# Graph network stack: linear, hyperbolic-distance and rank-decayed neighbour layers

A Trainium2 kernel in raw Bass, and a series of changes to it. Each change is traced through the code, then its result is given.

The kernel runs several graph layers over 26 row blocks of 128 nodes, with raw instruction streams on the five engines and semaphores as the only ordering between them. The third layer is a loop of 52 units: the tensor engine's `distances` fills `dist_ps`, the vector engine's `front` reads it, the vector, scalar and gpsimd engines form the gains, and `sums` and `sums_turned` accumulate into `lo`. The fourth layer streams 13 adjacency column blocks through the two buffers `adj4[0]` and `adj4[1]`; `exponents` writes `exp_ps`, the scalar and vector engines turn it into `w_exp`, and `decayed` accumulates into `agg`. The vector engine adds the scaled sum to `base` in `result`, and the sync engine stores `o_buf`. Buffer reuse is governed by counts such as `apart`, `tr_ready`, `exps_made` and `exps_read`.

## The inputs

The reference program's inputs, by name, type and shape:

~~~text
x: float32 [3327, 64]
adj: float32 [3327, 3327]
L0_gnn_W: float32 [128, 64]
L0_gnn_b: float32 [64]
L1_gnn_t: float32 [1]
L1_gnn_B: float32 [64, 64]
L1_gnn_W1: float32 [65, 128]
L1_gnn_b1: float32 [128]
L1_gnn_W2: float32 [128, 64]
L1_gnn_b2: float32 [64]
L2_gnn_weight: float32 [64, 64]
L2_gnn_bias: float32 [64]
L3_gnn_weight: float32 [64, 64]
L3_gnn_bias: float32 [64]
~~~

## The kernel

This version passes the check below. Parts that the changes do not touch are left out, as marked.

~~~python
import concourse.bass as bass
from concourse import mybir
from contextlib import ExitStack
N = 3327
D = 64
HID = 128
P = 128
NB = 26
NP = NB * P
NC = NB // 2
CW = 2 * P
TURNS = 7
KN = 6
NW = D + 1
SPL = 3 * D
EXB = 38
UB = (8, 6)
UO = (0, 8)
UT = (2, 8)
HORIZON = 100
EDGE = 16384.0
MIN_NORM = 1e-15
LN_FLOOR = 2.0 ** -63
TANH_CLIP = 1.0 - 168 * 2.0 ** -24
EPS = 1e-05
L2_EPS = 1e-12
NORM_FLOOR = 2.0 ** -22
def gnn_stack(nc, x, adj_cols, adj_mask, w_self, w_neigh, b0, t1, bt1, w11, b11, w12, b12,
              w_hyp, b_hyp, w_dec, b_dec, out):
    fp32, bf16, i16 = mybir.dt.float32, mybir.dt.bfloat16, mybir.dt.int16
    ALU, ACT = mybir.AluOpType, mybir.ActivationFunctionType
    AX = mybir.AxisListType.X
    ctx = ExitStack()
    with ctx:
        cursor = [(nc.sbuf_base + 63) // 64 * 64]
        def place(name, shape, dt=fp32):
            n = 1
            for s in shape[1:]:
                n *= s
            at = cursor[0]
            cursor[0] = at + (n * mybir.dt.size(dt) + 31) // 32 * 32
            return nc.alloc_sbuf_tensor_at(name, shape, dt, offset=at)
        def sem(name):
            return ctx.enter_context(nc.semaphore(name))
# ... lines 45 to 87 left out
        row_quad = place("row_quad", [P, 2, 4, D])
        featT = place("featT", [D, 2, 4 * P])
        t_quad = place("t_quad", [P, 4, D])
        x2 = place("x2", [P, NB])
        x_b = place("x_b", [P, NB])
        pn = place("pn", [P, 8, NB])
        late = cursor[0]
        assert late <= nc.sbuf_base + 63 + 40000
        parts = nc.alloc_sbuf_tensor_at("parts", [P, NB, TURNS * D], bf16, offset=adj_at)
        assert TURNS <= 8 and late <= adj_at
        UW = [n * P for n in UB]
        gain = [place(f"gain{k}", [P, UW[k % 2]]) for k in range(4)]
        nrm = [place(f"nrm{u}", [P, UW[u]]) for u in range(2)]
        atanh = [place(f"atanh{u}", [P, UW[u]]) for u in range(2)]
        den = place("den", [P, UW[0]])
        dist = [place(f"dist{k}", [P, UW[k]]) for k in range(2)]
        p_dir = [place(f"p_dir{u}", [P, UW[u]]) for u in range(2)]
        p_tr = [place(f"p_tr{u}", [P, 6 * P]) for u in range(2)]
        xrow = place("xrow", [P, EXB, NW])
# ... lines 107 to 125 left out
        lo = ctx.enter_context(nc.psum_tensor("lo", [P, 2048], fp32))
        hi = ctx.enter_context(nc.psum_tensor("hi", [P, 2048], fp32))
# ... lines 128 to 137 left out
        def acc_at(j):
            return j * 72 + j // 7 * 8
# ... lines 140 to 194 left out
        dir_used = sem("dir_used")
        tr_used = sem("tr_used")
        quad_ready = sem("quad_ready")
        quad_turned = sem("quad_turned")
        feat_ready = sem("feat_ready")
        sums_read = sem("sums_read")
        lin_ready = sem("lin_ready")
        lin_read = sem("lin_read")
        x3_ready = sem("x3_ready")
        counts_turned = sem("counts_turned")
        counts_copied = sem("counts_copied")
        nv_ready = sem("nv_ready")
        tanh3_ready = sem("tanh3_ready")
        adj4_loaded = [sem(f"adj4_loaded{k}") for k in range(2)]
        exps_made = [sem(f"exps_made{k}") for k in range(2)]
        exps_read = [sem(f"exps_read{k}") for k in range(2)]
        out_made = sem("out_made")
        out_sent = [sem(f"out_sent{k}") for k in range(2)]
        block = ctx.enter_context(nc.Block())
        class Chain:
            def __init__(self, eng, s):
                self.eng, self.s, self.n, self.base = eng, s, 0, 0
            def __call__(self, ins):
                ins.then_inc(self.s, 1)
                self.n += 1
                self.eng.wait_ge(self.s, self.base + self.n)
            def go(self, ins):
                ins.then_inc(self.s, 1)
                self.n += 1
            def turn(self, start, index, steps):
                self.base, self.n = start + index * steps, 0
        def each_pair(eng, body):
            body(0, 0)
            body(1, 1)
            with eng.Fori(2, NC - 1, 2) as c:
                body(c, 0)
                body(c + 1, 1)
            body(NC - 1, 0)
        UNITS = 4 * NC
        QUADS = [(j, min(4, NB - j)) for j in range(0, NB, 4)]
        NQ = len(QUADS)
        NORMS_AT = NC - NQ
        GROUP = [(j, min(4, NB - j)) for j in range(0, NB, 4)]
        GROUPS = ((len(GROUP) + 1) // 2, len(GROUP) // 2)
        W_SHIFT = 128.0 * HORIZON - EDGE
        def wide(v, n=D):
            return v.unsqueeze(2).broadcast_to([P, v.shape[1], n])
        def pair(t, c):
            return t[:, bass.ds(2 * c, 2)]
        @block.sync
        def _(sp):
            sp.dma_start(x_all[:, :, :], x).then_inc(x_all_loaded, 16)
            for dst, src in ((w0, (w_self, w_neigh, b0)),):
                sp.dma_start(dst[0:D, 0:D], src[0]).then_inc(weights_loaded, 16)
                sp.dma_start(dst[0:D, D:2 * D], src[1]).then_inc(weights_loaded, 16)
                sp.dma_start(dst[D:NW, 0:D], src[2]).then_inc(weights_loaded, 16)
            sp.dma_start(w1u[0:D, 0:D], bt1).then_inc(weights_loaded, 16)
            sp.dma_start(w1h[:, :], w11[0:D, :]).then_inc(weights_loaded, 16)
            sp.dma_start(t_rows[0:1], w11[D:NW, :]).then_inc(weights_loaded, 16)
            sp.dma_start(t_rows[1:2], b11).then_inc(weights_loaded, 16)
            sp.dma_start(t_one[:, :], t1).then_inc(weights_loaded, 16)
            sp.dma_start(w1o[:, :], w12).then_inc(weights_loaded, 16)
            sp.dma_start(w1u[D:NW, D:2 * D], b12).then_inc(weights_loaded, 16)
            for c in range(NC):
                if c >= 3:
                    sp.wait_ge(base_ready, c - 2)
                sp.dma_start(x_in[:, c % 3], pair(x, c)).then_inc(x_in_sem[c % 3], 16)
            sp.wait_ge(h2_ready, NC)
            sp.dma_start(w2h[:, :], w_hyp).then_inc(late_loaded, 16)
            sp.dma_start(b2_all[:, :], b_hyp.broadcast_to([P, D])).then_inc(late_loaded, 16)
            sp.dma_start(w3d[:, :], w_dec).then_inc(late_loaded, 16)
            sp.dma_start(b3_all[:, :], b_dec.broadcast_to([P, D])).then_inc(late_loaded, 16)
            def load_mask(i, r, u, s):
                if not isinstance(s, int) or s >= 1:
                    sp.wait_ge(tr_ready, 2 * (4 * s + 2 * r + u) - 6)
                    sp.wait_ge(dir_ready[u], 2 * s + r - 1)
                at = u * (UW[0] + 6 * P)
                sp.dma_start(mask[u][r][:, :], adj_mask[i, :, at:at + UW[u] + 6 * P]) \
                    .then_inc(mask_loaded[u][r], 16)
            for r in range(2):
                for u in range(2):
                    load_mask(r, r, u, 0)
            with sp.Fori(1, NC) as s:
                for r in range(2):
                    for u in range(2):
                        load_mask(2 * s + r, r, u, s)
            def send(c, q):
                sp.wait_ge(out_made, c + 1)
                sp.dma_start(pair(out, c), o_buf[:, q]).then_inc(out_sent[q], 16)
            each_pair(sp, send)
            sp.wait_ge(out_sent[0], (NC + 1) // 2 * 16)
            sp.wait_ge(out_sent[1], NC // 2 * 16)
        @block.gpsimd
        def _(pool):
            def load_adj(c, q):
                pool.dma_start(adj[:, c], adj_cols[c]).then_inc(adj_loaded[q], 16)
# ... lines 291 to 294 left out
            pool.affine_select(out=ident[:, :], in_=ident[:, :], compare_op=ALU.not_equal, fill=1.0,
                               base=0, pattern=[[-1, P]], channel_multiplier=1).then_inc(consts_made, 1)
            hot = z_spl[:, :, SPL:SPL + NB]
            step(pool.memset(hot, 0.0))
            pool.affine_select(out=hot, in_=hot, compare_op=ALU.not_equal, fill=1.0,
                                    base=0, pattern=[[1, NB], [-1, NB]], channel_multiplier=0).then_inc(consts_made, 1)
            def next_adj(c, q):
                pool.wait_ge(adj_loaded[q], (c // 2) * 16)
                load_adj(c, q)
# ... lines 304 to 329 left out
            pool.affine_select(out=order[:, :], in_=order[:, :], compare_op=ALU.not_equal, fill=EDGE,
                               base=0, pattern=[[-1, P]], channel_multiplier=1).then_inc(late_made, 1)
            step(pool.memset(pick_b[:, :], 0.0))
            step(pool.affine_select(out=pick_b[:, :], in_=pick_b[:, :], compare_op=ALU.is_ge, fill=-1.0,
                                    base=-3, pattern=[[0, P]], channel_multiplier=1))
            pool.affine_select(out=pick_b[:, :], in_=pick_b[:, :], compare_op=ALU.not_equal, fill=1.0,
                               base=-3, pattern=[[0, P]], channel_multiplier=1).then_inc(late_made, 1)
            def split_rows(c):
                pool.wait_ge(h2_ready, c + 1)
                v, rest, got = pair(h2, c), rows[:, :, 0:D], pair(parts, c)
                part = [got[:, :, k * D:(k + 1) * D] for k in range(TURNS)]
                step(pool.tensor_copy(part[5], v))
                step(pool.tensor_tensor(rest, v, part[5], ALU.subtract))
                step(pool.tensor_copy(part[6], rest))
                pool.tensor_tensor(part[4], rest, part[6], ALU.subtract).then_inc(parts_ready, 1)
                pool.wait_ge(parts_ready, c + 1)
            pool.wait_ge(agg_ready, NC + 2)
            for c in range(NC):
                split_rows(c)
            pool.wait_ge(h2_ready, NC)
            pool.tensor_copy(xrow[:, 0:NB, 0:D], h2[:, :, :]).then_inc(xrow_ready, 1)
            pool.tensor_copy(xrow[:, NB:EXB, 0:D], h2[:, 0:EXB - NB, :]).then_inc(xrow_ready, 1)
            def norm(t, k):
                if not isinstance(t, int) or t >= 2:
                    pool.wait_ge(atanh_ready, t - 1)
                pool.wait_ge(inv_ready, t + 1)
                pool.tensor_tensor(nrm[k % 2][:, :], dist[k % 2][:, :], gain[k][:, :], ALU.mult).then_inc(nrm_ready, 1)
            def twice_atanh(t, k):
                u = k % 2
                pool.wait_ge(logs_ready, t + 1)
                pool.tensor_tensor(atanh[u][:, :], atanh[u][:, :], nrm[u][:, :], ALU.subtract) \
                    .then_inc(atanh_ready, 1)
            def masked(s, r):
                t = 4 * s + 2 * r
                pool.wait_ge(gain_ready, t + 1)
                pool.wait_ge(mask_loaded[0][r], 16 * s + 16)
                if not isinstance(t, int) or t >= 2:
                    pool.wait_ge(dir_used, t - 1)
                pool.tensor_tensor(p_dir[0][:, :], gain[2 * r][:, :], mask[0][r][:, 0:UW[0]], ALU.mult) \
                    .then_inc(dir_ready[0], 1)
# ... lines 370 to 380 left out
            def load_adj4(c, q):
                pool.dma_start(adj4[q][:, :], adj_cols[c]).then_inc(adj4_loaded[q], 16)
            load_adj4(0, 0)
            units(0)
            with pool.Fori(1, NC) as s:
                units(s)
            norm(UNITS - 1, 3)
            twice_atanh(UNITS - 2, 2)
            masked(NC - 1, 1)
            twice_atanh(UNITS - 1, 3)
            pool.wait_ge(tr_used, UNITS)
            load_adj4(1, 1)
            step(pool.memset(later[:, :, :], 0.0))
            pool.affine_select(out=later[:, :, :], in_=later[:, :, :], compare_op=ALU.is_ge, fill=-128.0,
                               base=0, pattern=[[1, NB], [0, P]], channel_multiplier=-1).then_inc(late_made, 1)
            def next_adj4(c, q):
                pool.wait_ge(exps_made[0], GROUPS[0] * (c - 1))
                pool.wait_ge(exps_made[1], GROUPS[1] * (c - 1))
                load_adj4(c, q)
            with pool.Fori(2, NC - 1, 2) as c:
                next_adj4(c, 0)
                next_adj4(c + 1, 1)
            next_adj4(NC - 1, 0)
        @block.scalar
        def _(act):
            step = Chain(act, act_step)
            def settled():
                act.wait_ge(x_all_loaded, 16)
            def root(n, dst, src):
                act.wait_ge(var_ready, n + 1)
                act.activation(dst, src, ACT.Sqrt).then_inc(root_ready, 1)
            def deviation(n, dst, src):
                act.wait_ge(var_ready, n + 1)
                act.activation(dst, src, ACT.Sqrt, scale=1.0 / D, bias=EPS).then_inc(root_ready, 1)
            deviation(0, st_all[:, 2, :], st_all[:, 1, :])
            act.wait_ge(bias_ps_ready, 1)
            act.activation(bias11[:, :], one[:, 0:1], ACT.Copy).then_inc(bias_ready, 1)
            def copy_hT(c):
                act.wait_ge(turned, NQ + c + 1)
                act.activation(hT[0:D, :], tp[0:D, 0:CW], ACT.Copy).then_inc(hT_ready, 1)
            for i, (j, n) in enumerate(QUADS):
                act.wait_ge(turned, i + 1)
# ... lines 423 to 426 left out
            for k in range(NC + 1):
# ... lines 428 to 432 left out
                if c >= 0:
                    act.wait_ge(hid_ready, c + 1)
                    act.activation(hidT[:, :], mm[:, 0:CW], ACT.Tanh, bias=bias11[:, :]).then_inc(tanh_ready, 1)
                if k < NC:
                    deviation(2 * k + 2, small[:, 9, :], small[:, 8, :])
                if c >= 0:
                    act.wait_ge(ux_ready, c + 1)
                    if c >= 1:
                        act.wait_ge(base_ready, c)
                    act.activation(ux_in[:, :, :], ux[:, :, 0:2 * D], ACT.Copy).then_inc(ux_copied, 1)
            def copy_parts(c):
                act.wait_ge(parts_ready, c + 1)
                got = pair(parts, c)
                for to, part in ((2, 5), (0, 6)):
                    ins = act.activation(got[:, :, to * D:(to + 2) * D].rearrange("p b (k d) -> p b k d", k=2),
                                         got[:, :, part * D:(part + 1) * D].unsqueeze(2)
                                         .broadcast_to([P, 2, 2, D]), ACT.Copy)
                ins.then_inc(parts_copied, 1)
            for c in range(NC):
                deviation(2 * NC + 1 + c, small[:, 9, :], small[:, 8, :])
                if c >= 4:
                    copy_parts(c - 4)
            for c in range(NC - 4, NC):
                copy_parts(c)
            act.wait_ge(h2_ready, NC)
            def copy_own(c):
                act.wait_ge(parts_turned, c + 1)
                act.activation(pair(own, c).rearrange("p b k n -> p b (k n)"),
                               agg[:, c % 2 * 2:c % 2 * 2 + 2, 0:3 * P], ACT.Copy, scale=-2.0).then_inc(own_copied, 1)
            def copy_far_n(k):
                j, n = QUADS[k]
                act.wait_ge(norms_turned, k + 1)
                act.activation(far_n[:, j * P:(j + n) * P], ux_bank[0:KN, 0:n * P], ACT.Copy) \
                    .then_inc(far_n_copied, 1)
            for c in range(NC):
                copy_own(c)
                if c >= NORMS_AT:
                    copy_far_n(c - NORMS_AT)
            for k in range(0, NQ, 2):
                j, n = QUADS[k]
                act.wait_ge(row_ready, k + 1)
                act.activation(x_b_row[:, j * P:(j + n) * P], agg[:, k % 4, 0:n * P], ACT.Copy) \
                    .then_inc(row_copied[0], 1)
            act.preload_act_table_set("natural_log_exp_and_others")
            def inverse(t, k):
                act.wait_ge(prod_ready, t + 1)
                step(act.activation(gain[k][:, :], gain[k][:, :], ACT.Ln, bias=LN_FLOOR))
                act.activation(gain[k][:, :], gain[k][:, :], ACT.Exp, scale=-0.5).then_inc(inv_ready, 1)
            def logs(t, k):
                u = k % 2
                act.wait_ge(nrm_ready, t + 1)
                step(act.activation(nrm[u][:, :], nrm[u][:, :], ACT.Relu, scale=-1.0, bias=TANH_CLIP))
                if not isinstance(t, int) or t >= 2:
                    act.wait_ge(gain_ready, t - 1)
                act.activation(atanh[u][:, :], nrm[u][:, :], ACT.Ln, scale=-1.0, bias=1.0 + TANH_CLIP)
                act.activation(nrm[u][:, :], nrm[u][:, :], ACT.Ln, bias=1.0 - TANH_CLIP).then_inc(logs_ready, 1)
# ... lines 489 to 506 left out
            def copy_feat(i):
                w = QUADS[i % NQ][1] * P
                act.wait_ge(quad_turned, i + 1)
                if i >= 2:
                    act.wait_ge(lin_ready, i - 1)
                act.activation(featT[:, i % 2, 0:w], (tp, ux_bank)[i % 2][0:D, 0:w], ACT.Copy) \
                    .then_inc(feat_ready, 1)
# ... lines 514 to 522 left out
            def group_weights(c, q, g):
                (j, n), k = GROUP[g], g % 2
                act.wait_ge(exps_made[k], GROUPS[k] * c + g // 2 + 1)
                if g == 0 and (not isinstance(c, int) or c >= 2):
                    act.wait_ge(agg_ready, 2 * NC + c - 1)
                act.activation(w_exp[q][:, j:j + n, :].rearrange("p j n -> p (j n)"),
                               exp_ps[k][:, 0:n * CW], ACT.Relu, bias=W_SHIFT).then_inc(exps_read[k], 1)
            for g in range(len(GROUP)):
                group_weights(0, 0, g)
# ... lines 532 to 534 left out
            def weights(c, q):
                for g in range(0, len(GROUP), 2):
                    group_weights(c, q, g)
# ... lines 538 to 543 left out
        def _(pe):
# ... lines 545 to 548 left out
            def turn_pair(c):
                pe.wait_ge(h_ready, NQ + c + 1)
                pe.wait_ge(hT_ready, NQ + c)
                for b in range(2):
                    ins = pe.matmul(tp[0:D, b * P:(b + 1) * P], t_c[:, b, :], ident[:, :], start=True, stop=True)
                ins.then_inc(turned, 1)
            def turn_first(i):
                pe.wait_ge(h_ready, i + 1)
                if i >= 2:
                    pe.wait_ge(hT_ready, i - 1)
                for m in range(QUADS[i][1]):
                    ins = pe.transpose((tp, ux_bank)[i % 2][0:D, m * P:(m + 1) * P], h_quad[:, i % 2, m, :],
                                       ident[:, :])
                ins.then_inc(turned, 1)
# ... lines 563 to 574 left out
            def gather(c, b, n, terms, width, first=0, last=NB):
                if b == 0 and first == 0 and n >= 2:
                    pe.wait_ge(agg_read, n - 1)
                for j in range(first, last):
                    ins = pe.matmul(agg[:, n % 2 * 2 + b, 0:width],
                                    adj[:, c, j * CW + b * P:j * CW + (b + 1) * P],
                                    terms[:, j, 0:width], start=(j == 0), stop=(j == NB - 1))
                if b == 1 and last == NB:
                    ins.then_inc(agg_ready, 1)
            EARLY = NC - 3
# ... lines 585 to 619 left out
            pe.wait_ge(agg_read, 2 * NC)
            def distances(s, r, u):
                t = 4 * s + 2 * r + u
                if t >= 1:
                    pe.wait_ge(apart, t)
                i = 2 * s + r
                for k, (w, v) in enumerate(((own[:, i, 0, :], far12), (own[:, i, 1, :], far12),
                                            (own[:, i, 2, :], far31), (own_n[:, i * P:(i + 1) * P], far_n))):
                    for at in range(0, UW[u], 512):
                        n = min(512, UW[u] - at)
                        col = s * CW + UO[u] * P + at
                        ins = pe.matmul(dist_ps[:, at:at + n], w, v[:, col:col + n], start=k == 0, stop=k == 3)
                ins.then_inc(dist_ready, 1)
            def turn_norms(k):
                j, n = QUADS[k]
# ... lines 635 to 665 left out
            for k, (j, n) in enumerate(QUADS):
                pe.wait_ge(far_n_copied, k + 1)
                if k >= 4:
                    pe.wait_ge(row_copied[k % 2], (k - 4) // 2 + 1)
                pe.matmul(agg[:, k % 4, 0:n * P], pick_b[:, :], far_n[:, j * P:(j + n) * P],
                          start=True, stop=True).then_inc(row_ready, 1)
            pe.wait_ge(row_copied[0], (NQ + 1) // 2)
            pe.wait_ge(row_copied[1], NQ // 2)
            for b in range(4):
                pe.matmul(agg[:, b, :], zero_row[:, 0:P], zero_row[:, :], start=True, stop=False,
                          skip_group_check=True)
            def turn_gains(s, r, u):
                t = 4 * s + 2 * r + u
                pe.wait_ge(gain_ready, t + 1)
                for h in range(2):
                    if t >= 1:
                        pe.wait_ge(tr_ready, 2 * t - 1 + h)
                    for k in range(3):
                        at = (UT[u] - UO[u] + 3 * h + k) * P
                        ins = pe.transpose(turn_ps[:, h, k * P:(k + 1) * P], gain[2 * r + u][:, at:at + P],
                                           ident[:, :])
                    ins.then_inc(turn_ready, 1)
            def sums(s, r, u):
                pe.wait_ge(dir_ready[u], 2 * s + r + 1)
                for k in range(UB[u]):
                    at = acc_at((2 * s + UO[u] + k) % NB)
                    ins = pe.matmul(lo[:, at:at + NW], p_dir[u][:, k * P:(k + 1) * P],
                                    xrow[:, 2 * s + r, :], start=False, stop=False, skip_group_check=True)
                ins.then_inc(dir_used, 1)
            def sums_turned(s, r, u):
                at = acc_at(2 * s + r)
                for h in range(2):
                    pe.wait_ge(tr_ready, 2 * (4 * s + 2 * r + u) + 1 + h)
                    for k in range(3):
                        m = 3 * h + k
                        ins = pe.matmul(lo[:, at:at + NW], p_tr[u][:, m * P:(m + 1) * P],
                                        xrow[:, 2 * s + UT[u] + m, :], start=False, stop=False,
                                        skip_group_check=True)
                ins.then_inc(tr_used, 1)
            order_of = [(s, r, u) for s in range(NC) for r in range(2) for u in range(2)]
            for t in range(UNITS + 4):
                if t == 3:
                    pe.wait_ge(wrapped, 5)
                if t + 1 < UNITS:
                    distances(*order_of[t + 1])
                if t >= 4:
                    sums(*order_of[t - 4])
                    sums_turned(*order_of[t - 4])
                if 3 <= t < UNITS + 3:
                    turn_gains(*order_of[t - 3])
            pe.wait_ge(late_loaded, 64)
            pe.wait_ge(sums_read, 1)
            for k, (j, n) in enumerate(QUADS):
                if k >= 2:
                    pe.wait_ge(counts_copied, k - 1)
                for m in range(n):
                    ins = pe.matmul(agg[0:NB, k % 2, m * P:(m + 1) * P], counts[:, j + m, :],
                                    ident16[:, :], start=True, stop=True)
                ins.then_inc(counts_turned, 1)
            def turn_quad(i):
                pe.wait_ge(quad_ready, i + 1)
                if i >= 2:
                    pe.wait_ge(feat_ready, i - 1)
                for m in range(QUADS[i % NQ][1]):
                    ins = pe.transpose((tp, ux_bank)[i % 2][0:D, m * P:(m + 1) * P], row_quad[:, i % 2, m, :],
                                       ident[:, :])
                ins.then_inc(quad_turned, 1)
            def linear(i, w):
                pe.wait_ge(feat_ready, i + 1)
                if i >= 2:
                    pe.wait_ge(lin_read, i - 1)
                for m in range(QUADS[i % NQ][1]):
                    ins = pe.matmul((mm, one)[i % 2][:, m * D:(m + 1) * D], featT[:, i % 2, m * P:(m + 1) * P],
                                    w[:, :], start=True, stop=True)
                ins.then_inc(lin_ready, 1)
            def exponents(c, g):
                (j, n), k = GROUP[g], g % 2
                if g >= 2 or c >= 1:
                    pe.wait_ge(exps_read[k], GROUPS[k] * c + g // 2)
                for m in range(n):
                    dst = exp_ps[k][:, m * CW:(m + 1) * CW]
                    pe.matmul(dst, order[:, :], adj4[c % 2][:, (j + m) * CW:(j + m + 1) * CW],
                              start=True, stop=False)
                    ins = pe.matmul(dst, later[:, j + m, :], countsT[:, c * CW:(c + 1) * CW],
                                    start=False, stop=True)
                ins.then_inc(exps_made[k], 1)
            for first, w in ((0, w2h), (NQ, w3d)):
# ... lines 753 to 757 left out
                if first == 0:
                    pe.wait_ge(lin_read, NQ)
                    pe.wait_ge(counts_copied, NQ)
                    pe.wait_ge(late_made, 4)
                    pe.wait_ge(adj4_loaded[0], 16)
                    for g in range(len(GROUP)):
                        exponents(0, g)
                    for k in range(2):
                        pe.wait_ge(exps_read[k], GROUPS[k])
            pe.wait_ge(lin_read, 2 * NQ)
            def decayed(c, g):
                todo = [(b, j) for b in range(2) for j in range(NB)]
                first, last = (len(todo) * x // len(GROUP) for x in (g, g + 1))
                if g == 0:
                    for k in range(2):
                        pe.wait_ge(exps_read[k], GROUPS[k] * (c + 1))
                    if c >= 2:
                        pe.wait_ge(agg_read, 2 * NC + c - 1)
                for b, j in todo[first:last]:
                    ins = pe.matmul(agg[:, c % 2 * 2 + b, 0:SPL],
                                    w_exp[c % 2][:, j, b * P:(b + 1) * P].bitcast(bf16),
                                    s_spl[:, j, :], start=(j == 0), stop=(j == NB - 1))
                if g == len(GROUP) - 1:
                    ins.then_inc(agg_ready, 1)
            for c in range(1, NC + 1):
                if c < NC:
                    pe.wait_ge(adj4_loaded[c % 2], (c // 2 + 1) * 16)
                for g in range(len(GROUP)):
                    if c < NC:
                        exponents(c, g)
                    decayed(c - 1, g)
        @block.vector
        def _(dve):
            step = Chain(dve, dve_step)
            s = [small[:, k, :] for k in range(16)]
            def root(n):
                dve.wait_ge(root_ready, n + 1)
            dve.memset(hT[D:NW, :], 1.0).then_inc(rows_made, 1)
            dve.memset(hT4[D:NW, :, :], 1.0).then_inc(rows_made, 1)
            dve.memset(w0[D:NW, D:2 * D], 0.0).then_inc(rows_made, 1)
            dve.memset(w1u[0:D, D:2 * D], 0.0).then_inc(rows_made, 1)
            dve.memset(w1u[D:NW, 0:D], 0.0).then_inc(rows_made, 1)
            dve.wait_ge(x_all_loaded, 16)
            sa = [st_all[:, k, :] for k in range(4)]
            step(dve.tensor_reduce(sa[0], x_all[:, :, :], AX, ALU.add))
            step(dve.scalar_tensor_tensor(x_all[:, :, :], wide(sa[0]), -1.0 / D, x_all[:, :, :], ALU.mult, ALU.add))
            step(dve.tensor_tensor(sq_all[:, :, :], x_all[:, :, :], x_all[:, :, :], ALU.mult))
            dve.tensor_reduce(sa[1], sq_all[:, :, :], AX, ALU.add).then_inc(var_ready, 1)
            root(0)
            step(dve.reciprocal(sa[3], sa[2]))
            def norm0(i):
                j, n = QUADS[i]
                if i >= 2:
                    dve.wait_ge(turned, i - 1)
                dve.scalar_tensor_tensor(h_quad[:, i % 2, 0:n], x_all[:, j:j + n], 0.0, wide(sa[3][:, j:j + n]),
                                         ALU.max, ALU.mult).then_inc(h_ready, 1)
            def split(chain, dst, v, rest, last):
                chain(dve.tensor_copy(dst[:, :, 0:D], v))
                chain(dve.tensor_tensor(rest, v, dst[:, :, 0:D], ALU.subtract))
                chain(dve.tensor_copy(dst[:, :, D:2 * D], rest))
                dve.tensor_tensor(dst[:, :, 2 * D:SPL], rest, dst[:, :, D:2 * D], ALU.subtract).then_inc(last, 1)
            norm0(0)
            norm0(1)
# ... lines 821 to 827 left out
            def layer_norm(v, h, n, event):
                step(dve.tensor_reduce(s[7], v, AX, ALU.add))
                step(dve.scalar_tensor_tensor(t_b[:, :, :], wide(s[7]), -1.0 / D, v, ALU.mult, ALU.add))
                step(dve.tensor_tensor(t_c[:, :, :], t_b[:, :, :], t_b[:, :, :], ALU.mult))
                dve.tensor_reduce(s[8], t_c[:, :, :], AX, ALU.add).then_inc(var_ready, 1)
                root(n)
                step(dve.reciprocal(s[10], s[9]))
                dve.scalar_tensor_tensor(h, t_b[:, :, :], 0.0, wide(s[10]), ALU.max, ALU.mult) \
                    .then_inc(event, 1)
            def sum_parts(v):
                return v.rearrange("p b (k d) -> p b d k", k=3)
# ... lines 839 to 884 left out
            step.turn(start3, 0, 0)
            dve.wait_ge(h2_ready, NC)
            step(dve.memset(zero_row[:, :], 0.0))
            step(dve.memset(norms[:, :, 3:6], 1.0))
# ... lines 889 to 898 left out
            for c in range(NC):
# ... lines 900 to 905 left out
                if c >= NORMS_AT:
                    j, n = QUADS[c - NORMS_AT]
                    dve.wait_ge(norms_turned, c - NORMS_AT + 1)
                    dve.tensor_copy(own_n[:, j * P:(j + n) * P], one[0:KN, 0:n * P]).then_inc(own_n_copied, 1)
            for k in range(1, NQ, 2):
                j, n = QUADS[k]
# ... lines 912 to 914 left out
            for far in (far12, far31):
                dve.tensor_copy(far[:, NP:EXB * P], far[:, 0:EXB * P - NP]).then_inc(wrapped, 1)
            dve.wait_ge(xrow_ready, 2)
            step.go(dve.tensor_scalar(xrow[:, 0:NB, D:NW], n2, 1.0, None, ALU.add))
            dve.tensor_scalar(xrow[:, NB:EXB, D:NW], x2[:, 0:EXB - NB].unsqueeze(2), 1.0, None, ALU.add) \
                .then_inc(wrapped, 1)
            dve.wait_ge(far_n_copied, NQ)
            dve.tensor_copy(far_n[:, NP:EXB * P], far_n[:, 0:EXB * P - NP]).then_inc(wrapped, 1)
            dve.wait_ge(row_copied[0], (NQ + 1) // 2)
            dve.wait_ge(row_copied[1], NQ // 2)
            dve.tensor_copy(x_b_row[:, NP:EXB * P], x_b_row[:, 0:EXB * P - NP]).then_inc(wrapped, 1)
            dve.wait_ge(wrapped, 5)
            start3 += step.n
            step.turn(start3, 0, 0)
            def front(s, r, u):
                t = 4 * s + 2 * r + u
                if not isinstance(t, int) or t >= 1:
                    dve.wait_ge(prod_ready, t)
                dve.wait_ge(dist_ready, t + 1)
                d, w = den[:, 0:UW[u]], dist_ps[:, 0:UW[u]]
                step(dve.scalar_tensor_tensor(d, x_b_row[:, bass.ds(s * CW + UO[u] * P, UW[u])],
                                              x_b[:, bass.ds(2 * s + r, 1)], w, ALU.mult, ALU.add))
                if not isinstance(t, int) or t >= 2:
                    dve.wait_ge(nrm_ready, t - 1)
                dve.scalar_tensor_tensor(dist[u][:, :], d, NORM_FLOOR, w, ALU.mult, ALU.max) \
                    .then_inc(apart, 1)
            def product(s, r, u):
                t = 4 * s + 2 * r + u
                dve.wait_ge(apart, t + 1)
                if not isinstance(t, int) or t >= 4:
                    dve.wait_ge(tr_ready, 2 * t - 6)
                    dve.wait_ge(dir_ready[u], 2 * s + r - 1)
                dve.scalar_tensor_tensor(gain[2 * r + u][:, :], den[:, 0:UW[u]], MIN_NORM, dist[u][:, :], ALU.max, ALU.mult) \
                    .then_inc(prod_ready, 1)
            def back(s, r, u):
                t = 4 * s + 2 * r + u
                dve.wait_ge(atanh_ready, t + 1)
                dve.scalar_tensor_tensor(gain[2 * r + u][:, :], atanh[u][:, :], 0.5, gain[2 * r + u][:, :], ALU.mult, ALU.mult) \
                    .then_inc(gain_ready, 1)
                dve.wait_ge(gain_ready, t + 1)
                dve.wait_ge(mask_loaded[u][r], 16 * s + 16)
                if u == 1:
                    if not isinstance(t, int) or t >= 2:
                        dve.wait_ge(dir_used, t - 1)
                    dve.tensor_tensor(p_dir[u][:, :], gain[2 * r + u][:, :], mask[u][r][:, 0:UW[u]], ALU.mult) \
                        .then_inc(dir_ready[u], 1)
            def back_turned(s, r, u):
                t = 4 * s + 2 * r + u
                if not isinstance(t, int) or t >= 2:
                    dve.wait_ge(tr_used, t - 1)
                for h in range(2):
                    dve.wait_ge(turn_ready, 2 * t + h + 1)
                    dve.tensor_tensor(p_tr[u][:, 3 * h * P:3 * (h + 1) * P], turn_ps[:, h, 0:3 * P],
                                      mask[u][r][:, UW[u] + 3 * h * P:UW[u] + 3 * (h + 1) * P], ALU.mult) \
                        .then_inc(tr_ready, 1)
# ... lines 970 to 995 left out
            step(dve.tensor_tensor(p[3], p[3], p[4], ALU.mult))
            dve.wait_ge(tr_used, UNITS)
            u_sum, tmp, lin = post[0], post[1], post[2]
            for b in range(4):
# ... lines 1000 to 1008 left out
            def rows_out(i, v, scale, op0):
                j, n = QUADS[i % NQ]
                if i >= 2:
                    dve.wait_ge(quad_turned, i - 1)
                dve.scalar_tensor_tensor(row_quad[:, i % 2, 0:n], v[:, j:j + n], 0.0 if op0 == ALU.max else 1.0,
                                         wide(scale[:, j:j + n]), op0, ALU.mult).then_inc(quad_ready, 1)
            def product(i):
                dve.wait_ge(lin_ready, i + 1)
                n = QUADS[i % NQ][1]
                return (mm, one)[i % 2][:, 0:n * D].rearrange("p (b n) -> p b n", b=n)
            def take(i):
                j, n = QUADS[i]
                dve.tensor_tensor(lin[:, j:j + n], product(i), b2_all[:, :].unsqueeze(1).broadcast_to([P, n, D]),
                                  ALU.add).then_inc(lin_read, 1)
                dve.wait_ge(lin_read, i + 1)
                step(dve.tensor_tensor(tmp[:, j:j + n], lin[:, j:j + n], lin[:, j:j + n], ALU.mult))
                ins = dve.tensor_reduce(p[5][:, j:j + n], tmp[:, j:j + n], AX, ALU.add)
                step.go(ins) if i < NQ - 1 else ins.then_inc(var_ready, 1)
            def ahead(first, out_of, into):
                out_of(first)
                out_of(first + 1)
                for i in range(first, first + NQ):
                    if i + 2 < first + NQ:
                        out_of(i + 2)
                    into(i)
            dve.wait_ge(late_loaded, 64)
            def agg_out(i):
                j, n = QUADS[i]
                step(dve.tensor_tensor(t_quad[:, 0:n], h2[:, j:j + n], wide(p[2][:, j:j + n]), ALU.mult))
                step(dve.tensor_tensor(u_sum[:, j:j + n], u_sum[:, j:j + n], t_quad[:, 0:n], ALU.subtract))
                rows_out(i, u_sum, p[3], ALU.mult)
            ahead(0, agg_out, take)
            root(3 * NC + 1)
            dve.tensor_scalar(p[6], p[6], MIN_NORM, None, ALU.max).then_inc(nv_ready, 1)
            dve.wait_ge(nv_ready, 1)
            step(dve.reciprocal(p[5], p[6]))
            dve.wait_ge(tanh3_ready, 1)
            step(dve.tensor_tensor(p[7], p[7], p[5], ALU.mult))
            step(dve.tensor_tensor(lin[:, :, :], lin[:, :, :], wide(p[7]), ALU.mult))
            dve.tensor_tensor(base[:, :, :], base[:, :, :], lin[:, :, :], ALU.add).then_inc(x3_ready, 1)
            dve.wait_ge(x3_ready, 1)
            hc, sq4 = post[0], post[1]
            step(dve.tensor_reduce(p[0], base[:, :, :], AX, ALU.add))
            step(dve.scalar_tensor_tensor(hc[:, :, :], wide(p[0]), -1.0 / D, base[:, :, :], ALU.mult, ALU.add))
            step(dve.tensor_tensor(sq4[:, :, :], hc[:, :, :], hc[:, :, :], ALU.mult))
            dve.tensor_reduce(p[3], sq4[:, :, :], AX, ALU.add).then_inc(var_ready, 1)
            step(dve.tensor_tensor(base[:, :, :], base[:, :, :],
                                   b3_all[:, :].unsqueeze(1).broadcast_to([P, NB, D]), ALU.add))
            root(3 * NC + 2)
            step(dve.reciprocal(p[3], p[2]))
            def split4(i):
                j, n = QUADS[i % NQ]
                split(step, s_spl[:, j:j + n], product(i), t_quad[:, 0:n], lin_read)
            ahead(NQ, lambda i: rows_out(i, hc, p[3], ALU.max), split4)
            start4 = start3 + step.n
            def layer4(c, q):
                for g, (j, n) in enumerate(GROUP):
                    if g % 2 == 1:
                        dve.wait_ge(exps_made[1], GROUPS[1] * c + g // 2 + 1)
                        if g == 1 and (not isinstance(c, int) or c >= 2):
                            dve.wait_ge(agg_ready, 2 * NC + c - 1)
                        dve.tensor_scalar(w_exp[q][:, j:j + n, :].rearrange("p j n -> p (j n)"),
                                          exp_ps[1][:, 0:n * CW], W_SHIFT, 0.0, ALU.add, ALU.max) \
                            .then_inc(exps_read[1], 1)
            def result(c, q):
                step.turn(start4, c, 1)
                dve.wait_ge(agg_ready, 2 * NC + c + 1)
                dve.tensor_reduce(t_a[:, :, :], sum_parts(agg[:, 2 * q:2 * q + 2, 0:SPL]), AX, ALU.add) \
                    .then_inc(agg_read, 1)
                dve.wait_ge(agg_read, 2 * NC + c + 1)
                if not isinstance(c, int) or c >= 2:
                    dve.wait_ge(out_sent[q], c // 2 * 16)
                step(dve.tensor_scalar(t_a[:, :, :], t_a[:, :, :], 2.0 ** (127 - HORIZON), None, ALU.mult))
                dve.tensor_tensor(o_buf[:, q], t_a[:, :, :], pair(base, c), ALU.add).then_inc(out_made, 1)
                dve.wait_ge(out_made, c + 1)
            def both(c, q):
                layer4(c, q)
                if not isinstance(c, int) or c >= 2:
                    result(c - 2, q)
            dve.wait_ge(lin_read, 2 * NQ)
            both(1, 1)
            both(2, 0)
            both(3, 1)
            with dve.Fori(4, NC - 1, 2) as c:
                both(c, 0)
                both(c + 1, 1)
            both(NC - 1, 0)
            result(NC - 2, 1)
            result(NC - 1, 0)
def kernel(x, adj, L0_gnn_W, L0_gnn_b, L1_gnn_t, L1_gnn_B, L1_gnn_W1, L1_gnn_b1, L1_gnn_W2, L1_gnn_b2,
# ... lines 1099 to 1131 left out
    for name, a in laid.items():
        arrays[f"in_{name}"] = np.ascontiguousarray(a)
        args.append(nc.dram_tensor(f"in_{name}", a.shape, mybir.dt.from_np(a.dtype), kind="ExternalInput").ap())
    args.append(nc.dram_tensor("out_rows", (P, NB, D), mybir.dt.float32, kind="ExternalOutput").ap())
# ... lines 1136 to 1139 left out
~~~

## The check

Each version is built for the chip and then run in the instruction-level simulator with its race detector on. The run must end, and the outputs must be finite and agree with the reference within bounds. A version can fail by a data race (a PSUM bank conflict among them), a semaphore race, a deadlock, NaN or inf, wrong values, a read of memory that it has not written, or a refusal by the build. The simulator fills memory that was never written with NaN and refuses most reads of bytes that still belong to an earlier tile.

## Change 1, to the kernel above

This one passes the check and is taken as given; a later change starts from it.

~~~diff
--- before.py
+++ after.py
@@ -94,7 +94,7 @@
         late = cursor[0]
         assert late <= nc.sbuf_base + 63 + 40000
         parts = nc.alloc_sbuf_tensor_at("parts", [P, NB, TURNS * D], bf16, offset=adj_at)
-        assert TURNS <= 8 and late <= adj_at
+        assert late <= adj_at and NB * TURNS * D <= 2 * NB * CW
         UW = [n * P for n in UB]
         gain = [place(f"gain{k}", [P, UW[k % 2]]) for k in range(4)]
         nrm = [place(f"nrm{u}", [P, UW[u]]) for u in range(2)]
@@ -201,6 +201,7 @@
         lin_ready = sem("lin_ready")
         lin_read = sem("lin_read")
         x3_ready = sem("x3_ready")
+        bias_added = sem("bias_added")
         counts_turned = sem("counts_turned")
         counts_copied = sem("counts_copied")
         nv_ready = sem("nv_ready")
@@ -244,10 +245,9 @@
         @block.sync
         def _(sp):
             sp.dma_start(x_all[:, :, :], x).then_inc(x_all_loaded, 16)
-            for dst, src in ((w0, (w_self, w_neigh, b0)),):
-                sp.dma_start(dst[0:D, 0:D], src[0]).then_inc(weights_loaded, 16)
-                sp.dma_start(dst[0:D, D:2 * D], src[1]).then_inc(weights_loaded, 16)
-                sp.dma_start(dst[D:NW, 0:D], src[2]).then_inc(weights_loaded, 16)
+            sp.dma_start(w0[0:D, 0:D], w_self).then_inc(weights_loaded, 16)
+            sp.dma_start(w0[0:D, D:2 * D], w_neigh).then_inc(weights_loaded, 16)
+            sp.dma_start(w0[D:NW, 0:D], b0).then_inc(weights_loaded, 16)
             sp.dma_start(w1u[0:D, 0:D], bt1).then_inc(weights_loaded, 16)
             sp.dma_start(w1h[:, :], w11[0:D, :]).then_inc(weights_loaded, 16)
             sp.dma_start(t_rows[0:1], w11[D:NW, :]).then_inc(weights_loaded, 16)
@@ -393,6 +393,10 @@
             step(pool.memset(later[:, :, :], 0.0))
             pool.affine_select(out=later[:, :, :], in_=later[:, :, :], compare_op=ALU.is_ge, fill=-128.0,
                                base=0, pattern=[[1, NB], [0, P]], channel_multiplier=-1).then_inc(late_made, 1)
+            pool.wait_ge(var_ready, 3 * NC + 3)
+            pool.wait_ge(late_loaded, 64)
+            pool.tensor_tensor(base[:, :, :], base[:, :, :], b3_all[:, :].unsqueeze(1).broadcast_to([P, NB, D]),
+                               ALU.add).then_inc(bias_added, 1)
             def next_adj4(c, q):
                 pool.wait_ge(exps_made[0], GROUPS[0] * (c - 1))
                 pool.wait_ge(exps_made[1], GROUPS[1] * (c - 1))
@@ -702,10 +706,17 @@
                                         xrow[:, 2 * s + UT[u] + m, :], start=False, stop=False,
                                         skip_group_check=True)
                 ins.then_inc(tr_used, 1)
+            def hold_clock(n):
+                idle_cols = counts[:, :, :].rearrange("p a b -> p (a b)")[:, 0:512]
+                for _ in range(n):
+                    pe.matmul(tp[:, :], ident16[:, :], idle_cols, start=True, stop=True)
             order_of = [(s, r, u) for s in range(NC) for r in range(2) for u in range(2)]
             for t in range(UNITS + 4):
                 if t == 3:
                     pe.wait_ge(wrapped, 5)
+                if t == UNITS:
+                    pe.wait_ge(apart, UNITS)
+                    hold_clock(8)
                 if t + 1 < UNITS:
                     distances(*order_of[t + 1])
                 if t >= 4:
@@ -713,6 +724,7 @@
                     sums_turned(*order_of[t - 4])
                 if 3 <= t < UNITS + 3:
                     turn_gains(*order_of[t - 3])
+            hold_clock(12)
             pe.wait_ge(late_loaded, 64)
             pe.wait_ge(sums_read, 1)
             for k, (j, n) in enumerate(QUADS):
@@ -764,6 +776,7 @@
                         exponents(0, g)
                     for k in range(2):
                         pe.wait_ge(exps_read[k], GROUPS[k])
+                    hold_clock(12)
             pe.wait_ge(lin_read, 2 * NQ)
             def decayed(c, g):
                 todo = [(b, j) for b in range(2) for j in range(NB)]
@@ -944,13 +957,13 @@
                 if not isinstance(t, int) or t >= 4:
                     dve.wait_ge(tr_ready, 2 * t - 6)
                     dve.wait_ge(dir_ready[u], 2 * s + r - 1)
-                dve.scalar_tensor_tensor(gain[2 * r + u][:, :], den[:, 0:UW[u]], MIN_NORM, dist[u][:, :], ALU.max, ALU.mult) \
-                    .then_inc(prod_ready, 1)
+                dve.scalar_tensor_tensor(gain[2 * r + u][:, :], den[:, 0:UW[u]], MIN_NORM, dist[u][:, :],
+                                         ALU.max, ALU.mult).then_inc(prod_ready, 1)
             def back(s, r, u):
                 t = 4 * s + 2 * r + u
                 dve.wait_ge(atanh_ready, t + 1)
-                dve.scalar_tensor_tensor(gain[2 * r + u][:, :], atanh[u][:, :], 0.5, gain[2 * r + u][:, :], ALU.mult, ALU.mult) \
-                    .then_inc(gain_ready, 1)
+                dve.scalar_tensor_tensor(gain[2 * r + u][:, :], atanh[u][:, :], 0.5, gain[2 * r + u][:, :],
+                                         ALU.mult, ALU.mult).then_inc(gain_ready, 1)
                 dve.wait_ge(gain_ready, t + 1)
                 dve.wait_ge(mask_loaded[u][r], 16 * s + 16)
                 if u == 1:
@@ -1052,8 +1065,6 @@
             step(dve.scalar_tensor_tensor(hc[:, :, :], wide(p[0]), -1.0 / D, base[:, :, :], ALU.mult, ALU.add))
             step(dve.tensor_tensor(sq4[:, :, :], hc[:, :, :], hc[:, :, :], ALU.mult))
             dve.tensor_reduce(p[3], sq4[:, :, :], AX, ALU.add).then_inc(var_ready, 1)
-            step(dve.tensor_tensor(base[:, :, :], base[:, :, :],
-                                   b3_all[:, :].unsqueeze(1).broadcast_to([P, NB, D]), ALU.add))
             root(3 * NC + 2)
             step(dve.reciprocal(p[3], p[2]))
             def split4(i):
@@ -1086,6 +1097,7 @@
                 if not isinstance(c, int) or c >= 2:
                     result(c - 2, q)
             dve.wait_ge(lin_read, 2 * NQ)
+            dve.wait_ge(bias_added, 1)
             both(1, 1)
             both(2, 0)
             both(3, 1)
~~~

## Change 2, on top of change 1

This one passes the check and is taken as given; some later changes start from it.

~~~diff
--- before.py
+++ after.py
@@ -408,8 +408,6 @@
         @block.scalar
         def _(act):
             step = Chain(act, act_step)
-            def settled():
-                act.wait_ge(x_all_loaded, 16)
             def root(n, dst, src):
                 act.wait_ge(var_ready, n + 1)
                 act.activation(dst, src, ACT.Sqrt).then_inc(root_ready, 1)
@@ -444,6 +442,7 @@
                     if c >= 1:
                         act.wait_ge(base_ready, c)
                     act.activation(ux_in[:, :, :], ux[:, :, 0:2 * D], ACT.Copy).then_inc(ux_copied, 1)
+            AHEAD = NC - 4
             def copy_parts(c):
                 act.wait_ge(parts_ready, c + 1)
                 got = pair(parts, c)
@@ -454,11 +453,8 @@
                 ins.then_inc(parts_copied, 1)
             for c in range(NC):
                 deviation(2 * NC + 1 + c, small[:, 9, :], small[:, 8, :])
-                if c >= 4:
-                    copy_parts(c - 4)
-            for c in range(NC - 4, NC):
-                copy_parts(c)
-            act.wait_ge(h2_ready, NC)
+                if c >= NC - AHEAD:
+                    copy_parts(c - NC + AHEAD)
             def copy_own(c):
                 act.wait_ge(parts_turned, c + 1)
                 act.activation(pair(own, c).rearrange("p b k n -> p b (k n)"),
@@ -468,8 +464,11 @@
                 act.wait_ge(norms_turned, k + 1)
                 act.activation(far_n[:, j * P:(j + n) * P], ux_bank[0:KN, 0:n * P], ACT.Copy) \
                     .then_inc(far_n_copied, 1)
+            act.wait_ge(h2_ready, NC)
             for c in range(NC):
                 copy_own(c)
+                if c + AHEAD < NC:
+                    copy_parts(c + AHEAD)
                 if c >= NORMS_AT:
                     copy_far_n(c - NORMS_AT)
             for k in range(0, NQ, 2):
@@ -714,9 +713,6 @@
             for t in range(UNITS + 4):
                 if t == 3:
                     pe.wait_ge(wrapped, 5)
-                if t == UNITS:
-                    pe.wait_ge(apart, UNITS)
-                    hold_clock(8)
                 if t + 1 < UNITS:
                     distances(*order_of[t + 1])
                 if t >= 4:
~~~

## Change 3, on top of change 2

~~~diff
--- before.py
+++ after.py
@@ -706,13 +706,16 @@
                                         skip_group_check=True)
                 ins.then_inc(tr_used, 1)
             def hold_clock(n):
-                idle_cols = counts[:, :, :].rearrange("p a b -> p (a b)")[:, 0:512]
                 for _ in range(n):
-                    pe.matmul(tp[:, :], ident16[:, :], idle_cols, start=True, stop=True)
+                    pe.matmul(tp[:, :], ident16[:, :], adj4[0][:, 0:512], start=True, stop=True)
             order_of = [(s, r, u) for s in range(NC) for r in range(2) for u in range(2)]
             for t in range(UNITS + 4):
                 if t == 3:
                     pe.wait_ge(wrapped, 5)
+                if t == UNITS:
+                    pe.wait_ge(apart, UNITS)
+                    pe.wait_ge(adj4_loaded[0], 16)
+                    hold_clock(14)
                 if t + 1 < UNITS:
                     distances(*order_of[t + 1])
                 if t >= 4:
@@ -720,7 +723,7 @@
                     sums_turned(*order_of[t - 4])
                 if 3 <= t < UNITS + 3:
                     turn_gains(*order_of[t - 3])
-            hold_clock(12)
+            hold_clock(16)
             pe.wait_ge(late_loaded, 64)
             pe.wait_ge(sums_read, 1)
             for k, (j, n) in enumerate(QUADS):
@@ -772,7 +775,7 @@
                         exponents(0, g)
                     for k in range(2):
                         pe.wait_ge(exps_read[k], GROUPS[k])
-                    hold_clock(12)
+                    hold_clock(14)
             pe.wait_ge(lin_read, 2 * NQ)
             def decayed(c, g):
                 todo = [(b, j) for b in range(2) for j in range(NB)]
~~~

The change makes `hold_clock` stream `adj4[0]` instead of `counts`, adds a call at `t == UNITS` behind `adj4_loaded[0]`, and alters the repeat counts. Two things are to be checked: whether the `tp` writes at `t == UNITS` come after every read of that bank, and whether the `hold_clock(14)` after `exponents(0, g)` finishes reading `adj4[0]` before `next_adj4(2, 0)` refills it.

`apart` rises once per `front`, on the second instruction that reads `dist_ps`. The new call waits for 52, the number of units, so `front` has no read open there. `pe.wait_ge(adj4_loaded[0], 16)` puts column block 0 in `adj4[0]` before the first streamed read, and `hold_clock(16)` stands behind that wait too.

`GROUP` has seven entries, so `GROUPS` is (4, 3). The seven `exponents(0, g)` calls raise `exps_made[0]` to 4 and `exps_made[1]` to 3. `next_adj4(2, 0)` asks for exactly 4 and 3; its DMA then rewrites all of `adj4[0]` and carries `adj4_loaded[0]` to 32.

The `hold_clock(14)` is issued after those seven groups and after `exps_read` reaches 4 and 3. Its matmuls read `adj4[0][:, 0:512]`, raise no semaphore for gpsimd, and stand behind a wait for 16 only. The `var_ready` and `late_loaded` waits that gpsimd passes ahead of the refill rest on nothing that the tensor engine issues from this call on. The refill can therefore write under the reads: a data race on `adj4[0]`. A chip's output would not suffer, because the products in `tp` are overwritten before `copy_feat` reads that bank.

Verdict: it fails with a data race.

Result: the version failed with a data race.

~~~text
RaceCondition: Single-core race (core 0)
READ(adj4_0_120) without proper synchronization with prior op WRITE(adj4_0_120) that updates adj4_loaded0 to 32, but this READ only waited on adj4_loaded0 >= 16. The prior op is SDMA packets on SWDGE queue 0 (qPoolDynamic) engines 0,1,2,3,4,5,6,7,8,9,10,11,12,13,14,15 (#15 on engine 0).
Prior Instruction I-757 :  PL DMACopy out=[dt.bfloat16@adj4_0_120_set:[[6656, 128], [1, 6656]], R64[Pool_bcreg0_lo:Pool_bcreg0_hi]] in=[dt.float32@in_adj_cols_set:R[Pool_tmp_755][[6656, 128], [1, 6656]], R64[Pool_bcreg0_lo:Pool_bcreg0_hi]] queue=qPoolDynamic mode=Copy oob_is_err=True cce_op=AluOpType.bypass single_packet=False ant_dge_precooked=False  update:S[adj4_loaded0]+=16
[cut]
~~~

## Change 4, on top of change 2

~~~diff
--- before.py
+++ after.py
@@ -705,10 +705,6 @@
                                         xrow[:, 2 * s + UT[u] + m, :], start=False, stop=False,
                                         skip_group_check=True)
                 ins.then_inc(tr_used, 1)
-            def hold_clock(n):
-                idle_cols = counts[:, :, :].rearrange("p a b -> p (a b)")[:, 0:512]
-                for _ in range(n):
-                    pe.matmul(tp[:, :], ident16[:, :], idle_cols, start=True, stop=True)
             order_of = [(s, r, u) for s in range(NC) for r in range(2) for u in range(2)]
             for t in range(UNITS + 4):
                 if t == 3:
@@ -720,7 +716,6 @@
                     sums_turned(*order_of[t - 4])
                 if 3 <= t < UNITS + 3:
                     turn_gains(*order_of[t - 3])
-            hold_clock(12)
             pe.wait_ge(late_loaded, 64)
             pe.wait_ge(sums_read, 1)
             for k, (j, n) in enumerate(QUADS):
@@ -772,7 +767,6 @@
                         exponents(0, g)
                     for k in range(2):
                         pe.wait_ge(exps_read[k], GROUPS[k])
-                    hold_clock(12)
             pe.wait_ge(lin_read, 2 * NQ)
             def decayed(c, g):
                 todo = [(b, j) for b in range(2) for j in range(NB)]
~~~

The change deletes `hold_clock` and its two remaining calls, leaving the other tensor engine instructions and all waits in place. Two things are to be checked: whether every later reader of `tp` takes data written by `turn_quad` and not by the deleted matmuls, and whether the waits on `late_loaded`, `sums_read` and `exps_read` alone order the matmuls that follow.

After the unit loop `tp` is read by `copy_feat(i)` for even `i`, behind `quad_turned` at `i + 1`. That count is raised by the last transpose of `turn_quad(i)`, which writes `tp[0:D]` over the same `n * P` columns that `copy_feat` takes. From `i = 2` on, `turn_quad` waits for `feat_ready` at `i - 1`, so the earlier copy is done. The scalar engine thus receives transposes of `row_quad`, and the deleted products were never consumed.

The deleted matmuls held no `wait_ge` and no `then_inc`, so no count changes. Ahead of `turn_quad(0)`, `turn_gains` of unit 51 waits for `gain_ready` at 52 and `sums_turned` for `tr_ready` at 104, which lie past every vector read of `dist_ps` and `turn_ps`. The `counts` matmuls still follow `sums_read`, and `late_loaded` at 64 covers four loads of 16.

In the `first == 0` branch `exps_read` must reach 4 and 3, all seven groups, before the second pass over `QUADS` writes PSUM. Each following matmul keeps its own wait.

Verdict: it passes the check.

Result: the version passed the check.

## Change 5, to the kernel above

~~~diff
--- before.py
+++ after.py
@@ -779,13 +779,14 @@
                                     s_spl[:, j, :], start=(j == 0), stop=(j == NB - 1))
                 if g == len(GROUP) - 1:
                     ins.then_inc(agg_ready, 1)
-            for c in range(1, NC + 1):
+            for c in range(NC + 1):
                 if c < NC:
                     pe.wait_ge(adj4_loaded[c % 2], (c // 2 + 1) * 16)
                 for g in range(len(GROUP)):
                     if c < NC:
                         exponents(c, g)
-                    decayed(c - 1, g)
+                    if c >= 1:
+                        decayed(c - 1, g)
         @block.vector
         def _(dve):
             step = Chain(dve, dve_step)
~~~

The change starts the last tensor engine loop at `c = 0`, so that `exponents(0, g)` is issued there as well, and guards `decayed` with `c >= 1`. Two things are to be checked: whether `adj4[0]` still holds column block 0 during that pass, and whether the counts of `exps_made` still match the thresholds in `group_weights`, `layer4` and `next_adj4`.

The `first == 0` branch already issues `exponents(0, g)` for all seven groups, which brings `exps_made[0]` to 4 and `exps_made[1]` to 3. `next_adj4(2, 0)` waits for exactly those counts and then starts the DMA that rewrites `adj4[0]` and carries `adj4_loaded[0]` to 32. The tensor engine meanwhile goes through the second `QUADS` pass and waits for `lin_read` at 14. The repeated pass then asks for `(0 // 2 + 1) * 16`, which is 16 and was met by the first load. Its first matmul reads the first 256 columns of `adj4[0]` with no order against the refill: a data race on that buffer.

The counts are a second fault. The extra pass lifts `exps_made` to 8 and 6. `group_weights(1, 1, 0)` asks for 5 and `layer4(1, 1)` for 4, so both would take the repeated pass for block 1. `next_adj4(3, 1)` asks for 8 and 6 and could refill `adj4[1]` before block 1 is used. The race is met first, because that opening matmul precedes every extra increment.

Verdict: it fails with a data race.

Result: the version failed with a data race.

~~~text
RaceCondition: Single-core race (core 0)
READ(adj4_0_120) without proper synchronization with prior op WRITE(adj4_0_120) that updates adj4_loaded0 to 32, but this READ only waited on adj4_loaded0 >= 16. The prior op is SDMA packets on SWDGE queue 0 (qPoolDynamic) engines 0,1,2,3,4,5,6,7,8,9,10,11,12,13,14,15 (#15 on engine 0).
Prior Instruction I-754 :  PL DMACopy out=[dt.bfloat16@adj4_0_120_set:[[6656, 128], [1, 6656]], R64[Pool_bcreg0_lo:Pool_bcreg0_hi]] in=[dt.float32@in_adj_cols_set:R[Pool_tmp_752][[6656, 128], [1, 6656]], R64[Pool_bcreg0_lo:Pool_bcreg0_hi]] queue=qPoolDynamic mode=Copy oob_is_err=True cce_op=AluOpType.bypass single_packet=False ant_dge_precooked=False  update:S[adj4_loaded0]+=16
[cut]
~~~
